# Timing of the deferred softmax-normalisation steps in the attention tail for the last head pair

A Trainium2 kernel in raw Bass for eight cores, reviewed for correctness before it was run.

## The reference

~~~python
import numpy as np
import jax
import jax.numpy as jnp
def _softmax(x, axis=-1):
    return jax.nn.softmax(x, axis=axis)
def _gelu(x):
    return jax.nn.gelu(x, approximate=True)
def _silu(x):
    return jax.nn.silu(x)
def _sigmoid(x):
    return jax.nn.sigmoid(x)
def _layernorm(x, axis=-1, eps=1e-5):
    m = jnp.mean(x, axis=axis, keepdims=True)
    v = jnp.var(x, axis=axis, keepdims=True)
    return (x - m) / jnp.sqrt(v + eps)
def _scatter_add(tgt, idx, src, axis=0):
    return tgt.at[idx].add(src)
def _segment_sum(src, seg, n):
    return jax.ops.segment_sum(src, seg, n)
kernel_name = 'mk_seq_preln_d1_jaxref_1024_a85a97'
def setup_inputs(seed: int = 0):
    np.random.seed(seed)
    _w = jnp.asarray
    def _L0_attn_setup():
        import jax, jax.numpy as jnp
        import numpy as np
        DIM = 1024
        NUM_HEADS = 16
        HEAD_DIM = DIM // NUM_HEADS
        SCALE = HEAD_DIM ** (-0.5)
        key = jax.random.key(seed)
        k1, k2, k3 = jax.random.split(key, 3)
        x = jax.random.normal(k1, (4, 2048, DIM), dtype=jnp.float32)
        w_qkv = jax.random.normal(k2, (DIM, 3 * DIM), dtype=jnp.float32) * DIM ** (-0.5)
        b_qkv = jnp.zeros((3 * DIM,), dtype=jnp.float32)
        w_proj = jax.random.normal(k3, (DIM, DIM), dtype=jnp.float32) * DIM ** (-0.5)
        b_proj = jnp.zeros((DIM,), dtype=jnp.float32)
        return {'x': x, 'w_qkv': w_qkv, 'b_qkv': b_qkv, 'w_proj': w_proj, 'b_proj': b_proj}
    _L0_attn_in = _L0_attn_setup()
    def _L0_ffn_setup():
        import jax, jax.numpy as jnp
        import numpy as np
        MANT_BITS = 8
        _PWL_X = jnp.linspace(-4.0, 4.0, 33, dtype=jnp.float32)
        _PWL_Y = 0.5 * _PWL_X * (1.0 + jax.lax.erf(_PWL_X / jnp.sqrt(jnp.float32(2.0))))
        def float2fix(x, mantissa_bits):
            s = jnp.float32(2.0 ** mantissa_bits)
            q = jnp.round(x * s) / s
            return x + jax.lax.stop_gradient(q - x)
        def pwlin_gelu_basic(x, mantissa_bits_in, mantissa_bits_out):
            xq = float2fix(x, mantissa_bits_in)
            y = jnp.interp(xq, _PWL_X, _PWL_Y)
            y = jnp.where(xq > 4.0, xq, jnp.where(xq < -4.0, jnp.float32(0.0), y))
            return float2fix(y, mantissa_bits_out)
        key = jax.random.key(seed)
        k_x, k_w1, k_b1, k_w2, k_b2 = jax.random.split(key, 5)
        dim, ff_dim = (1024, 4096)
        B, S = (32, 512)
        sc1 = 1.0 / np.sqrt(dim)
        sc2 = 1.0 / np.sqrt(ff_dim)
        return {'x': jax.random.normal(k_x, (B, S, dim), dtype=jnp.float32), 'w1': jax.random.uniform(k_w1, (dim, ff_dim), jnp.float32, -sc1, sc1), 'b1': jax.random.uniform(k_b1, (ff_dim,), jnp.float32, -sc1, sc1), 'w2': jax.random.uniform(k_w2, (ff_dim, dim), jnp.float32, -sc2, sc2), 'b2': jax.random.uniform(k_b2, (dim,), jnp.float32, -sc2, sc2)}
    _L0_ffn_in = _L0_ffn_setup()
    _d = {
        "L0_attn_x": _L0_attn_in["x"],
        "L0_attn_w_qkv": _L0_attn_in["w_qkv"],
        "L0_attn_b_qkv": _L0_attn_in["b_qkv"],
        "L0_attn_w_proj": _L0_attn_in["w_proj"],
        "L0_attn_b_proj": _L0_attn_in["b_proj"],
        "L0_ffn_w1": _L0_ffn_in["w1"],
        "L0_ffn_b1": _L0_ffn_in["b1"],
        "L0_ffn_w2": _L0_ffn_in["w2"],
        "L0_ffn_b2": _L0_ffn_in["b2"],
    }
    _x0 = _d["L0_attn_x"]
    _d["L0_attn_x"] = jax.random.normal(jax.random.fold_in(jax.random.key(seed), 1), (16, 2048, 1024), dtype=_x0.dtype)
    del _x0
    return _d
def reference(L0_attn_x, L0_attn_w_qkv, L0_attn_b_qkv, L0_attn_w_proj, L0_attn_b_proj, L0_ffn_w1, L0_ffn_b1, L0_ffn_w2, L0_ffn_b2):
    def _L0_attn_ref(x, w_qkv, b_qkv, w_proj, b_proj):
        import jax, jax.numpy as jnp
        import numpy as np
        DIM = 1024
        NUM_HEADS = 16
        HEAD_DIM = DIM // NUM_HEADS
        SCALE = HEAD_DIM ** (-0.5)
        b, n, c = x.shape
        qkv = x @ w_qkv + b_qkv
        qkv = qkv.reshape(b, n, 3, NUM_HEADS, HEAD_DIM)
        qkv = jnp.transpose(qkv, (2, 0, 3, 1, 4))
        q, k, v = (qkv[0], qkv[1], qkv[2])
        attn = jnp.einsum('bhqd,bhkd->bhqk', q, k) * SCALE
        attn = jax.nn.softmax(attn, axis=-1)
        out = jnp.einsum('bhqk,bhkd->bhqd', attn, v)
        out = jnp.transpose(out, (0, 2, 1, 3)).reshape(b, n, c)
        return out @ w_proj + b_proj
    def _L0_ffn_ref(x, w1, b1, w2, b2):
        import jax, jax.numpy as jnp
        import numpy as np
        MANT_BITS = 8
        _PWL_X = jnp.linspace(-4.0, 4.0, 33, dtype=jnp.float32)
        _PWL_Y = 0.5 * _PWL_X * (1.0 + jax.lax.erf(_PWL_X / jnp.sqrt(jnp.float32(2.0))))
        def float2fix(x, mantissa_bits):
            s = jnp.float32(2.0 ** mantissa_bits)
            q = jnp.round(x * s) / s
            return x + jax.lax.stop_gradient(q - x)
        def pwlin_gelu_basic(x, mantissa_bits_in, mantissa_bits_out):
            xq = float2fix(x, mantissa_bits_in)
            y = jnp.interp(xq, _PWL_X, _PWL_Y)
            y = jnp.where(xq > 4.0, xq, jnp.where(xq < -4.0, jnp.float32(0.0), y))
            return float2fix(y, mantissa_bits_out)
        h = jnp.einsum('bsd,df->bsf', x, w1) + b1
        h = float2fix(h, MANT_BITS)
        h = pwlin_gelu_basic(h, MANT_BITS, MANT_BITS)
        h = float2fix(h, MANT_BITS)
        out = jnp.einsum('bsf,fd->bsd', h, w2) + b2
        return float2fix(out, MANT_BITS)
    x = L0_attn_x
    x = x + _L0_attn_ref(_layernorm(x, axis=-1), L0_attn_w_qkv, L0_attn_b_qkv, L0_attn_w_proj, L0_attn_b_proj)
    x = x + _L0_ffn_ref(_layernorm(x, axis=-1), L0_ffn_w1, L0_ffn_b1, L0_ffn_w2, L0_ffn_b2)
    return x
~~~

## The kernel before

This version passed the check below.

Parts that the change does not touch are left out, as marked.

~~~python
import contextlib
import numpy as np
import concourse.bass as bass
import concourse.mybir as mybir
from concourse.bass_utils import run_bass_kernel_spmd
F32 = mybir.dt.float32
BF16 = mybir.dt.bfloat16
I32 = mybir.dt.int32
I16 = mybir.dt.int16
AF = mybir.ActivationFunctionType
ALU = mybir.AluOpType
AX = mybir.AxisListType
NSEQ = 2
S = 2048
D = 1024
FF = 4096
NDC = 8
NTT = 16
NPAIR = 8
NG = NSEQ * NPAIR
QB = 512
NQB = S // QB
NKT = S // 128
TB = 512
NB = NSEQ * S // TB
NHM = FF // 128
NHP = NHM // 2
SCALE = 64.0 ** -0.5
EPS = 1e-5
RSQ_MAGIC = 1597463007.0
GUARD = 60.0
class Sem:
    def __init__(self, es, nc, name):
        self.sem = es.enter_context(nc.semaphore(name))
# ... lines 35 to 38 left out
class Queue:
# ... lines 40 to 53 left out
    def do(self, toks, fn, inc=True):
        ws = self.waits(toks)
        tok = self.sem.bump(1) if inc else None
        self.items.append((ws, fn, self.sem.sem if inc else None, 1))
        return tok
    def dma(self, toks, sem, fn):
# ... lines 60 to 103 left out
def build():
    nc = bass.Bass("TRN2", target_bir_lowering=False, dynamic_dma_scratch_size=16384)
    def dram(name, shape, dt, kind):
        return nc.dram_tensor(name, shape, dt, kind=kind).ap()
# ... lines 108 to 125 left out
    with es:
        def sb(name, shape, dt, st=None):
            return (st or es).enter_context(nc.sbuf_tensor(name, shape, dt))
# ... lines 129 to 135 left out
        c025 = sb("c025", [128, 1], F32)
        gb = sb("gb", [128, NG], F32)
        gm = sb("gm", [128, 4], F32)
        gmb = sb("gmb", [128, 2], BF16)
# ... lines 140 to 151 left out
        pS = es.enter_context(nc.psum_tensor("pS", [128, 2, 1024], F32))
        pO = es.enter_context(nc.psum_tensor("pO", [128, 2, 512], F32))
        pF = es.enter_context(nc.psum_tensor("pF", [128, 2, 512], F32))
# ... lines 155 to 166 left out
        PT = sb("PT", [128, 6, 1024], BF16, esA)
# ... lines 168 to 239 left out
        def load_wv(s, nb):
            prev = wv_last.get((s, nb - 1) if nb else (s - 1, 1))
            wv_tok[(s, nb)] = gp.dma([prev], s_wv, lambda e, nb=nb: e.dma_start(
                out=wv[:],
# ... lines 244 to 252 left out
        def x_load(src, ring, after=(), by=None):
            k, fr = ring.take()
            by, on = (gp, s_xlg) if by is gp else (sy, s_xl)
            tok = by.dma([*fr, *after], on[k], lambda e, k=k, src=src: e.dma_start(out=xslot[k], in_=src))
            return k, tok
# ... lines 258 to 296 left out
        def ln_apply(k, r, toks, eng, ring=None):
            j, fr = xtr.take()
            if eng is sc:
                t = sc.do([*fr, *toks], lambda e: e.activation(
                    xntm[:, j, :], xslot[k], AF.Identity, bias=r[:, 1:2], scale=r[:, 0:1]))
            else:
                t = ve.do([*fr, *toks], lambda e: e.tensor_scalar(
                    xntm[:, j, :], xslot[k], r[:, 0:1], r[:, 1:2], ALU.mult, ALU.add))
# ... lines 305 to 312 left out
        def transposes(row, dst, dst_free, eng):
# ... lines 314 to 322 left out
            if eng is sc:
                t = sc.do([t, *dst_free], lambda e: e.copy(dst, src))
            else:
                t = ve.do([t, *dst_free], lambda e: e.tensor_copy(dst, src))
            fring.give(f, t)
# ... lines 328 to 336 left out
        def qk_tile(g, which, tb, eng):
# ... lines 338 to 350 left out
            if eng is sc:
                t = sc.do([t, t_const, att_last_qk.get(g - 3)], lambda e: e.activation(
                    dst[:, r, cols], fb[f], AF.Identity, bias=bias))
            else:
                t = ve.do([t, t_const, att_last_qk.get(g - 3)], lambda e: e.tensor_scalar(
                    dst[:, r, cols], fb[f], bias, None, ALU.add))
# ... lines 357 to 384 left out
        def qk_task(g):
            gt = []
            for which in (1, 0):
                for tb in range(4):
                    yield from qk_tile(g, which, tb, ve)
                    if which == 0 and g == NPAIR - 1:
                        load_xn(tb)
                at(2, lambda which=which: gt.append(guard_norm(which)))
            if 2 < g + 2 < NG:
                load_wqk(g + 2)
            at(7, lambda: guard(g, gt))
        def pe_last():
            return (pe.sem, pe.sem.n)
        def v_task(s, nb, tts):
            for tt in tts:
# ... lines 400 to 407 left out
                def ev(e, f=f, tt=tt):
                    return e.tensor_tensor(vt[nb][:, tt, :], fb[f], bvbc[:, nb * 512:(nb + 1) * 512], ALU.add)
                t = ve.do([t, t_later if nb else t_bv, free], ev)
                fring.give(f, t)
                v_tok[(s, nb, tt)] = t
                if tt == NTT - 1 and (s, nb) != (1, 1):
                    load_wv(*((s, 1) if nb == 0 else (1, 0)))
        s_sg = [sem("s_sg0"), sem("s_sg1")]
        s_xn = [sem(f"s_xn{i}") for i in range(4)]
# ... lines 417 to 464 left out
        proj_x = {}
        def load_pl(s, tt):
            if tt >= NTT:
                return
            i, fr = plring.take()
            by, on = (gp, s_plg) if s else (sy, s_pl)
            proj_pl[(s, tt)] = i, by.dma([*fr, *[att_store[(s * NPAIR + p, tt // 4)] for p in range(NPAIR)]], on[i],
                                         lambda e: e.dma_start(out=pl[:, i, :, :], in_=attd[s, tt]))
        def load_res(s, tt, ring):
            if tt >= NTT:
                return
            if s == 0:
                k, tx = x_load(x[0, tt * 128:(tt + 1) * 128, :], ring)
                def bias():
                    proj_x[(s, tt)] = k, gp.do([tx, t_later], lambda e: e.tensor_tensor(
                        xslot[k], xslot[k], bpbc[:], ALU.add))
                at(1, bias)
            else:
                proj_x[(s, tt)] = x_load(x1s[1, tt * 128:(tt + 1) * 128, :], ring, [xb_tok[tt]], gp)
        def proj_ahead(s, tts, ring):
            for tt in tts:
                load_pl(s, tt)
                load_res(s, tt, ring)
                yield
        def proj_task(s, tts, ring, banks, bring):
            late = []
            for tt in tts:
                row = tt * 128
                i, tl = proj_pl.pop((s, tt))
                for nb in range(2):
                    f, fr = bring.take()
                    cols = slice(nb * 512, (nb + 1) * 512)
                    for dc in range(NDC):
                        t = pe.do([*fr, tl, t_later], lambda e, dc=dc, f=f, i=i, cols=cols: e.matmul(
                            banks[f], pl[:, i, dc, :], wpj[:, dc, cols],
                            start=(dc == 0), stop=(dc == NDC - 1)), inc=(dc == NDC - 1))
                        if late and nb == 0 and dc in (3, 7):
                            late.pop(0)()
                        yield
                    k, tx = proj_x[(s, tt)]
                    t2 = ve.do([t, tx], lambda e, f=f, k=k, cols=cols: e.tensor_tensor(
                        xslot[k][:, cols], banks[f], xslot[k][:, cols], ALU.add))
                    bring.give(f, t2)
                plring.give(i, t)
                n = s * 16 + tt
                if s == 0:
                    st_tok[n] = ln_stats(k, st2[:, n, :], [t2])
                def store(n=n, k=k, t2=t2, row=row):
                    x1_tok[n] = sy.dma([t2], s_xs[k], lambda e: e.dma_start(
                        out=x1s[s, row:row + 128, :], in_=xslot[k]))
                    ring.give(k, x1_tok[n], st_tok.get(n))
                load_pl(s, tt + 3)
                if s == 0:
                    at(1, store)
                    at(2, lambda tt=tt: load_res(s, tt + 2, ring))
                else:
                    late += [store, lambda tt=tt: load_res(s, tt + 3, ring)]
            for fn in late:
                fn()
        xn2_tok = {}
        w1_last = {}
        rstd_tok = {}
        def ln2_rstd(b):
            sl = slice(4 * b, 4 * b + 4)
            rstd_tok[b] = yield from ln_rstd_parts(st2[:, sl, :], lnr[:, sl, :],
                                                   [st_tok[4 * b + i] for i in range(4)], 256.0)
        def ln2_load(n, ring):
            s, tt = divmod(n, NTT)
            return x_load(x1s[s, tt * 128:(tt + 1) * 128, :], ring, [x1_tok[n]], gp)
        def ln2_put(b, i, row):
            xn2_tok[(b, i)] = transposes(row, xn2[:, b % 2, :, i * 128:(i + 1) * 128],
                                         [w1_last.get(b - 2), *t_xext], ve)
        def ln2_block(b, ring):
            visits = [4 * b + i + 4 * u for i in range(4) for u in ((0, 2) if 2 <= b < 6 else (0,))]
            side = ln2_rstd(b + 1) if 2 <= b < NB - 1 else iter(())
            got, late = {visits[0]: ln2_load(visits[0], ring)}, None
            yield
            for i, n in enumerate(visits):
                if i + 1 < len(visits):
                    got[visits[i + 1]] = ln2_load(visits[i + 1], ring)
                k, tok = got.pop(n)
                if n // 4 == b:
                    if late is not None:
                        ln2_put(b, *late)
                    next(side, None)
                    late = (n % 4, ln_apply(k, lnr[:, n, :], [rstd_tok[b], tok], sc, ring))
                else:
                    st_tok[n] = ln_stats(k, st2[:, n, :], [tok])
                    ring.give(k, st_tok[n])
                yield
            all_of(side)
            ln2_put(b, *late)
        def ln2_task(b, eng, ring):
            s, tb = divmod(b, 4)
            all_of(ln2_rstd(b))
            t = rstd_tok[b]
            late = None
            def load(i):
                return x_load(x1s[s, tb * TB + i * 128:tb * TB + (i + 1) * 128, :], ring, [x1_tok[4 * b + i]])
            ahead = load(0)
            yield
            for i in range(5):
                if i < 4:
                    k, tok = ahead
                if i < 3:
                    ahead = load(i + 1)
                yield
                if late is not None:
                    ln2_put(b, i - 1, late)
                yield
                if i < 4:
                    late = ln_apply(k, lnr[:, 4 * b + i, :], [t, tok], eng, ring)
                    yield
        later = {}
        clock = [0]
        def at(dt, fn):
            later.setdefault(clock[0] + dt, []).append(fn)
        s_dl, s_db, s_rb = (sem(n) for n in ("s_dl", "s_db", "s_rb"))
        s_at = [sem(f"s_at{i}") for i in range(3)]
        exp_tok = {}
        sfree = [None, None]
        pfree = [None] * 6
        ofree = [None]
        tail_n = [0]
        tail_mul = [None] * 3
        rb_free = [None]
        kcount = [0]
        def emit_qk(g, qb, kts, base):
            s, p = divmod(g, NPAIR)
            r = g % 3
            for i, kt in enumerate(kts):
                n = base + i
                sl = n % 2
                need = [q_tok[(g, 0, qb)], q_tok[(g, 1, kt // 4)], sfree[sl]]
                pe.do(need, lambda e, kt=kt, sl=sl: e.matmul(
                    pS[:, sl, 0:512], kp[0:64, r, kt * 128:(kt + 1) * 128], qp[0:64, r, qb * QB:(qb + 1) * QB],
                    start=True, stop=True, skip_group_check=True), inc=False)
                t = pe.do([], lambda e, kt=kt, sl=sl: e.matmul(
                    pS[:, sl, 512:1024], kp[64:128, r, kt * 128:(kt + 1) * 128],
                    qp[64:128, r, qb * QB:(qb + 1) * QB], start=True, stop=True, skip_group_check=True))
                att_last_qk[g] = t
                pl_ = n % 6
                t = sc.do([t, gb_tok[g], pfree[pl_]], lambda e, sl=sl, pl_=pl_: e.activation(
                    PT[:, pl_, :], pS[:, sl, :], AF.Exp, bias=gb[:, g:g + 1], scale=SCALE))
                sfree[sl] = t
                exp_tok[(g, qb, kt)] = (t, pl_)
        def emit_pv(g, qb, kts):
            s, p = divmod(g, NPAIR)
            nb, h = divmod(2 * p, 8)
            got = [exp_tok.pop((g, qb, kt)) for kt in kts]
            for kt, (t, pl_) in zip(kts, got):
                need = [t, v_tok[(s, nb, kt)], ofree[0] if kt == 0 else None]
                for j in range(4):
                    c = (h + j % 2) * 64 + j // 2 * 32
                    pe.do(need, lambda e, kt=kt, pl_=pl_, j=j, c=c: e.matmul(
                        pO[32 * j:32 * j + 32, 0, :], vt[nb][:, kt, c:c + 32],
                        PT[:, pl_, j % 2 * 512:(j % 2 + 1) * 512], start=(kt == 0), stop=(kt == NKT - 1),
                        skip_group_check=True, tile_position=(0, 32 * j)), inc=False)
            for i in range(0, len(kts), 2):
                for j in range(4):
                    pl_ = got[i + j // 2][1]
                    t = pe.do([], lambda e, kt=kts[i], pl_=pl_, j=j: e.matmul(
                        pO[32 * j:32 * j + 32, 1, :], ones32[:],
                        PT[:, pl_, j % 2 * 512:(j % 2 + 1) * 512], start=(kt == 0), stop=(kt == NKT - 2),
                        skip_group_check=True, tile_position=(0, 32 * j)), inc=(j == 3))
                pfree[got[i][1]] = pfree[got[i + 1][1]] = t
            att_last_pv[(s, nb)] = t
            if kts[-1] == NKT - 1:
                emit_tail(g, qb, t)
        def emit_tail(g, qb, t_pv):
            s, p = divmod(g, NPAIR)
            n = tail_n[0]
            tail_n[0] += 1
            d, u, a = n % 2, n % 3, n % 3
            st = {}
            ve.do([t_pv, tail_mul[u]], lambda e: e.tensor_copy(ue[:, u, :], pO[:, 0, :]), inc=False)
            t = ve.do([de_free[0]], lambda e: e.tensor_copy(de[:], pO[:, 1, :]))
            ofree[0] = t
            for j in range(4):
                st["l"] = sy.dma([t, dn_free[0]], s_dl, lambda e, j=j: e.dma_start(
                    out=dn[:, j, :], in_=de[32 * j:32 * j + 1, :].rearrange("o (q c) -> o q c", c=32)))
            de_free[0] = st["l"]
            def step2():
                t = ve.do([st["l"]], lambda e: e.tensor_tensor(
                    dn[:, 0:2, :], dn[:, 0:2, :], dn[:, 2:4, :], ALU.add))
                t = ve.do([t], lambda e: e.reciprocal(dn[:, 0:2, :], dn[:, 0:2, :]))
                dn_free[0] = st["b"] = sy.dma([t], s_db, lambda e: e.dma_start(
                    out=denb[d].rearrange("h (q c) -> q h c", c=32), in_=dn[:, 0:2, :]))
            def step3():
                for i in range(2):
                    st["rb"] = sy.dma([st["b"], rb_free[0]], s_rb, lambda e, i=i: e.dma_start(
                        out=rb[64 * i:64 * i + 64, :], in_=denb[d].unsqueeze(1).broadcast_to((2, 32, 512))))
            def step4():
                t = ve.do([st["rb"], at_free[a]], lambda e: e.tensor_tensor(
                    att[:, a, :], ue[:, u, :], rb[:], ALU.mult))
                tail_mul[u] = rb_free[0] = t
                at_free[a] = att_store[(g, qb)] = sy.dma([t], s_at[a], lambda e: e.dma_start(
                    out=attd[s, 4 * qb:4 * qb + 4, :, p, :].rearrange("t q n -> q t n"),
                    in_=att[:, a, :].rearrange("q (t n) -> q t n", n=128)))
            at(7, step2)
            at(12, step3)
            at(19, step4)
        de_free = [None]
        dn_free = [None]
        at_free = [None] * 3
        def tick():
            for fn in later.pop(clock[0], []):
                fn()
            clock[0] += 1
        load_wv(0, 0)
        load_wqk(0)
        t_const = load_consts()
        s_wd = sem("s_wd")
        w1d_tok = [None]
        def cast_w1(hm):
            w1d_tok[0] = gp.dma([pe_last()], s_wd, lambda e: e.dma_start(
                out=w1d[hm].rearrange("q (c n) -> q c n", n=128),
                in_=w1[:, hm * 128:(hm + 1) * 128].rearrange("(c q) n -> q c n", q=128)))
        s_wd2 = sem("s_wd2")
        w2d_tok = [None]
        def cast_w2(c):
            w2d_tok[0] = gp.dma([pe_last()], s_wd2, lambda e: e.dma_start(out=w2d[c], in_=w2[c * 128:(c + 1) * 128, :]))
        x_got = {}
        def first_load(tt):
            if tt < NTT:
                x_got[tt] = x_load(x[0, tt * 128:(tt + 1) * 128, :], xring)
        first_tok = {}
        def first_stats(tt):
            k, tok = x_got[tt]
            first_tok[tt] = ln_stats(k, lnst[:, tt, :], [tok])
            if tt % 4 == 3:
                sl = slice(tt - 3, tt + 1)
                first_tok[tt // 4, "r"] = ln_rstd_sqrt(lnst[:, sl, :], lnr[:, sl, :], [first_tok[tt]])
        def first_apply(tt):
            row = ln_apply(x_got[tt][0], lnr[:, tt, :], [first_tok[tt // 4, "r"], x_got[tt][1]], sc, xring)
            first_load(tt + 8)
            return row
        for tt in range(4):
            first_load(tt)
        t_bv = sy.dma([], s_bv, lambda e: e.dma_start(out=bvbc[:, 0:512], in_=bqkv[2048:2560].partition_broadcast(128)))
        for tt in range(4, 8):
            first_load(tt)
        for tt in range(4):
            first_stats(tt)
        row = first_apply(0)
        for gi in range(5):
            for i in range(4 if gi < 4 else 0):
                tt = 4 * gi + i
                if tt + 4 < NTT:
                    first_stats(tt + 4)
                    if tt + 5 == NTT:
                        table(AF.Exp)
                if gi > 0:
                    all_of(v_task(0, 0, (tt - 4,)))
                late = row
                if tt + 1 < NTT:
                    row = first_apply(tt + 1)
                xn_tok[(0, tt)] = transposes(late, xn[:, :, tt * 128:(tt + 1) * 128], [], sc)
            if gi > 0:
                all_of(qk_tile(0, 1, gi - 1, sc))
                all_of(qk_tile(0, 0, gi - 1, sc))
        guard(0, [guard_norm(1), guard_norm(0)])
        gp.wait([x_got[NTT - 1][1]])
        load_wqk(1)
        load_wqk(2)
        t_later = load_later()
        s_w1 = [sem(f"s_w1{i}") for i in range(5)]
        s_w2 = sem("s_w2")
        w1ring = Ring(range(5))
        w1_tok = {}
        w2_tok = []
        w_over = []
        def load_w1(i):
            if i >= NB * NHM:
                return
            k, fr = w1ring.take()
            w1_tok[i] = (sy.dma([*fr, w1d_tok[0], *w_over], s_w1[k], lambda e, k=k, i=i: e.dma_start(
                out=w1s[:, k, :, :], in_=w1d[i % NHM].rearrange("q (c n) -> q c n", n=128))), k)
        def ffn_start():
            at(8, over)
            yield
        def over():
            w_over.extend([pe_last(), (ve.sem, ve.sem.n), (sc.sem, sc.sem.n), stg_tok[14], stg_tok[15]])
            for i in range(5):
                at(1 + 6 * i, lambda i=i: load_w1(i))
        def load_w2():
            c = len(w2_tok)
            if c < NHM:
                w2_tok.append(gp.dma([*w_over, w2d_tok[0], pe_last()], s_w2, lambda e: e.dma_start(
                    out=w2b[:, c, :], in_=w2d[c])))
        PAIR = 4 * NKT // 2
        lanes = [
            Lane([(0, 0), (8, 33), (24, 98), (6 * PAIR - 1, 608)],
                 [v_task(0, 0, range(12, 16)), qk_task(1), v_task(0, 1, range(0, 4)), qk_task(2), v_task(0, 1, range(4, 8)),
                  qk_task(3), v_task(0, 1, range(8, 12)), qk_task(4), v_task(0, 1, range(12, 16)),
                  qk_task(5), qk_task(6), qk_task(7)]),
            Lane([(PAIR // 2, 0), (6 * PAIR - 32, 70)], [ln1_task()]),
            Lane([(6 * PAIR + 3, 0), (8 * PAIR - 8, 192)], [v_task(1, 0, range(16)), qk_task(8)]),
        ]
        t_xext = []
        pe.wait([t for f, toks in fring.free if f > 1 for t in toks])
        fring.free = [(f, toks) for f, toks in fring.free if f < 2]
        for n in range(NG * PAIR):
            g, m = divmod(n, PAIR)
            qb, j = divmod(m, NKT // 2)
            if n >= PAIR and n % 6 == 0:
                c = (n - PAIR) // 6
                if c < NHM:
                    cast_w1(c)
                elif c < 2 * NHM:
                    cast_w2(c - NHM)
            if n == PAIR:
                t_b1 = ve.do([t_later], lambda e: e.tensor_scalar(b1t[:], b1t[:], 256.0, None, ALU.mult))
            if n == 6 * PAIR:
                t_xext = [t for k, toks in xring.free if k >= 4 for t in toks]
                xring.free = [(k, toks) for k, toks in xring.free if k < 4]
            if n == 8 * PAIR:
                def pj(*tts):
                    return proj_task(0, tts, xring, fb, fring)
                def proj_third():
                    load_pl(0, 2)
                    yield
                lanes.append(Lane([(8 * PAIR, 0), (NG * PAIR - 3, 576 + 256 + 6)], [
                    qk_task(9), proj_ahead(0, (0, 1), xring), proj_third(), qk_task(10), v_task(1, 1, range(0, 4)), pj(0),
                    qk_task(11), v_task(1, 1, range(4, 8)), pj(1),
                    qk_task(12), v_task(1, 1, range(8, 12)), pj(2), v_task(1, 1, range(12, 16)),
                    qk_task(13), pj(3, 4), qk_task(14), pj(5, 6), qk_task(15), ffn_start(),
                    pj(7, 8, 9, 10, 11, 12, 13, 14, 15), proj_ahead(1, (0, 1), xring)]))
            if n == 14 * PAIR + 8:
                lanes.append(Lane([(n, 0), (NG * PAIR - 5, 28)], [ln2_task(0, ve, xring), ln2_task(1, ve, xring)]))
            if w_over and n % 2 == 0:
                load_w2()
            emit_qk(g, qb, (2 * j, 2 * j + 1), 2 * n)
            tick()
            if n % 2:
                for lane in lanes:
                    lane.step(n)
                prev = (g, qb, range(2 * j - 2, 2 * j + 2))
            elif n:
                emit_pv(*prev)
        tick()
        emit_pv(*prev)
        all_of(proj_ahead(1, (2,), xring))
        table(AF.Gelu)
        t_att_sc = (sc.sem, sc.sem.n)
        s_b2 = sem("s_b2")
        oring = Ring([])
        for i in range(2):
            oring.give(i, ofree[0])
        t_b2 = []
        def load_b2():
            t = sy.dma([(ve.sem, ve.sem.n)], s_b2, lambda e: e.dma_start(
                out=b2bc[:], in_=b2.partition_broadcast(128)))
            t_b2.append(ve.do([t], lambda e: e.tensor_scalar(b2bc[:], b2bc[:], 256.0, None, ALU.mult)))
        n_tok = {}
        u_tok = {}
        nf_tok = {}
        gel_tok = {}
        m_tok = {}
        w2_last = {}
        w2_bank = {}
        xres = {}
        out_toks = {}
        t32_free = [None]
        def w1_step(k):
            b, hp = divmod(k, NHP)
            sl = k % 2
            nb3 = k % 3
            nts = []
            for h in range(2):
                hm = 2 * hp + h
                wt, wk = w1_tok[k * 2 + h]
                for dc in range(NDC):
                    t = pe.do([wt, n_tok.get(k - 2), *[xn2_tok[(b, i)] for i in range(4)], t_att_sc],
                              lambda e, dc=dc, h=h, wk=wk: e.matmul(
                                  pS[:, sl, h * 512:(h + 1) * 512], w1s[:, wk, dc, :], xn2[:, b % 2, dc, :],
                                  start=(dc == 0), stop=(dc == NDC - 1)), inc=(dc == NDC - 1))
                    yield
                w1ring.give(wk, t)
                w1_last[b] = t
                load_w1(k * 2 + h + 5)
                nt_ = sc.do([t, m_tok.get(k - 3), t_b1], lambda e, h=h, hm=hm: e.activation(
                    n16[:, nb3, h * 512:(h + 1) * 512], pS[:, sl, h * 512:(h + 1) * 512], AF.Identity,
                    bias=b1t[:, hm:hm + 1], scale=1.0))
                if h == 0 and k > 0:
                    gelu_step(k - 1)
            n_tok[k] = nt_
            if k > 0:
                act_step(k - 1)
            t = ve.do([nt_, m_tok.get(k - 2), gel_tok.get(k - 2)], lambda e: e.tensor_scalar(
                nf[:, k % 2, :], n16[:, nb3, :], -64, None, ALU.bitwise_and))
            u_tok[k] = ve.do([t], lambda e: e.tensor_scalar(
                n16[:, nb3, :], n16[:, nb3, :], 63, 2, ALU.bitwise_and, ALU.logical_shift_left))
            nf_tok[k] = t
        def gelu_step(k):
            sc.do([nf_tok[k], m_tok.get(k - 2)], lambda e: e.activation(
                g0[:, k % 2, :], nf[:, k % 2, :], AF.Gelu, bias=0.0, scale=1.0 / 256.0), inc=False)
            gel_tok[k] = sc.do([], lambda e: e.activation(
                g1[:, k % 2, :], nf[:, k % 2, :], AF.Gelu, bias=c025[:, 0:1], scale=1.0 / 256.0))
        def act_step(k):
            b, hp = divmod(k, NHP)
            i, nb3 = k % 2, k % 3
# ... lines 867 to 876 left out
        def w2_half(b, h):
            j, half = divmod((0, 2, 4, 6, 1, 3, 5, 7)[h] if b == NB - 1 and h < 8 else h, 2)
            tt, nb = divmod(j, 2)
            cols = slice(nb * 512, (nb + 1) * 512)
# ... lines 881 to 911 left out
        NST = NB * NHP
# ... lines 913 to 920 left out
        for k in range(NST + 18):
# ... lines 922 to 928 left out
            if hp == 0 and 0 < b < NB - 1:
                lanes.append(Lane([(k, 0), (k + NHP - 1, 9 if 2 <= b + 1 < 6 else 5)], [ln2_block(b + 1, lring)]))
            if k == NHP - 6:
                lanes.append(Lane([(k, 0), (k + 4, 4)], [ln2_rstd(2)]))
# ... lines 933 to 937 left out
            if k == 7:
                t_gbuf.extend(att_store[(NG - 1, qb)] for qb in range(NQB))
                load_b2()
            for lane in lanes:
# ... lines 942 to 1001 left out
~~~

## The change

Each attention tail copies the unnormalised output and row sums out of PSUM. It then runs three deferred steps: reciprocal of the sums, broadcast of the reciprocals through DRAM into `rb`, and the multiply and store to `attd`. For the last head pair the broadcast now comes 10 ticks and the multiply 14 ticks after the tail, instead of 12 and 19. The final attention stores are issued earlier, so the second sequence's projection and the FFN phase wait less for them.

~~~diff
--- before.py
+++ after.py
@@ -661,10 +661,10 @@
                 at_free[a] = att_store[(g, qb)] = sy.dma([t], s_at[a], lambda e: e.dma_start(
                     out=attd[s, 4 * qb:4 * qb + 4, :, p, :].rearrange("t q n -> q t n"),
                     in_=att[:, a, :].rearrange("q (t n) -> q t n", n=128)))
             at(7, step2)
-            at(12, step3)
-            at(19, step4)
+            at(12 if g < NG - 1 else 10, step3)
+            at(19 if g < NG - 1 else 14, step4)
         de_free = [None]
         dn_free = [None]
         at_free = [None] * 3
         def tick():
~~~

## The check

The check is the build for the chip, then a run in the instruction-level simulator with its race detector on. The run must end, and the outputs must be finite and agree with the reference within bounds. The ways it can end:

A. it passes
B. a data race: two accesses to the same memory (SBUF, PSUM or DRAM) that nothing orders, a PSUM bank conflict among them
C. a semaphore race: a wait that different increments can meet, or an increment or clear that is not ordered with a wait and can change what the wait sees
D. deadlock or hang: instructions wait on each other for ever, whether the build finds the cycle, the simulator stops, or the run times out
E. NaN or inf turns up in an output or on the way
F. wrong values: finite, but they differ from the reference by more than the check allows
G. a read of memory that was never written or still holds another tile's data, or an access out of bounds
H. the build refuses the kernel: no space, an operand or instruction that the hardware rules do not allow, or a check of the builder such as low-precision accumulation
I. the chip stops the program with an error

## The review, before the run

**Tick arithmetic.** `tick()` runs once per `n`. `emit_tail` is called after the tick at `n = 32g + 8qb + 8`, so tails are 8 ticks apart. Let T be the clock at the tail of (14,3), emitted at n = 480.

| tail | emitted | step2 | step3 | step4 |
|---|---|---|---|---|
| (14,2) | T-8 | T-1 | T+4 | T+11 |
| (14,3) | T | T+7 | T+12 | T+19 |
| (15,0) | T+8 | T+15 | T+18 | T+22 |
| (15,1) | T+16 | T+23 | T+26 | T+30 |
| (15,2) | T+24 | T+31 | T+34 | T+38 |
| (15,3) | T+32 | T+39 | T+42 | T+46 |

Under the old delays, step3 of (15,0) fell at T+20, one tick after step4 of (14,3). It now falls at T+18, one tick before.

**`rb` (single buffer), least trusted.** Writers are the two DMAs of `step3`, which wait on `[st["b"], rb_free[0]]`. The reader is the multiply in `step4`, which alone sets `tail_mul[u] = rb_free[0] = t`. `rb_free[0]` is read when `step3` runs.
- At T+18 it still holds the multiply of (14,2), emitted at T+11. The multiply of (14,3) does not exist yet.
- The DMAs of (15,0) may therefore overwrite all 128 partitions of `rb` while (14,3) still needs its reciprocals.
- The other wait, `st["b"]`, leads back to `step2` of (15,0). That sits on the vector queue before the multiply of (14,3), so it gives no order.
- The sync queue's order does not help either, because the later multiply is on another engine.
- The sync queue's order alone does not put the new DMAs behind the (14,3) broadcast's own writes either. The Trainium skill's DMA page says that two DMAs on one queue do not order each other's writes.

If the overwrite lands first, (14,3) is scaled by the sums of (15,0). Those are finite values, but the race exists whichever way the timing falls.

**`s_rb`.** Each tail adds 32. The multiply of (14,3) waits for its own total while the 32 of (15,0) may already be arriving. The same DMA page warns that two in-flight DMAs sharing a semaphore can satisfy the earlier wait. This is a second symptom of the same missing edge. The conflicting write of `rb` precedes its own increment, so a memory report is more likely to come first.

**Inside the last pair.** step3 of the next tail is at 8+10 = 18 and step4 of the present one is at 14. The `rb_free` chain is sound there. Only the boundary between g = 14 and g = 15 is inverted.

**Checked and found safe.**
- `dn` and `de`: step2 is unchanged, and `dn_free` and `de_free` are set before the next tail uses them.
- `denb[d]`: the rewrite by (15,1) at T+23 follows the multiply of (14,3) on the vector queue, which waits for the broadcast that read it. The rewrite by (15,2) at T+31 follows (15,0)'s multiply at T+22.
- `ue[:, u, :]`: three slots. The copy at T+24 waits `tail_mul[u]` from T+19.
- `att[:, a, :]`: three slots guarded by `at_free[a]`, whose store is emitted before the slot's next multiply.
- PSUM `pO`: `ofree[0]` is set when the tail is emitted and is unaffected.
- `att_store[(15, qb)]` is set earlier than before, so `load_pl` and `t_gbuf` cannot miss a key they found before.
- Deadlock: every token names an instruction already emitted, so the waits stay acyclic. Shorter gaps can only stall a queue.
- Shapes, dtypes, space and instruction forms are unchanged. No read precedes a first write of `rb`.

**Chances.** A 4%, B 72%, C 17%, D 1%, E 1%, F 4%, G 1%, H 0%, I 0%.

Forecast: B

## The result

The version failed with a semaphore race.

~~~text
SemaphoreRace: DVE (I-21089) waits for semaphore $161 s_rb >= 1920, which can be met by SP (I-960) (incremented it to 1904), SP (I-961) (incremented it to 1920) and also by SP (I-978) (incremented it to 1936), SP (I-979) (incremented it to 1952): on hardware the wait may pass after either.
~~~

## The repair

A later version passed the same check. Against the failing version:

~~~diff
--- before.py
+++ after.py
@@ -656,20 +656,20 @@
                         out=rb[64 * i:64 * i + 64, :], in_=denb[d].unsqueeze(1).broadcast_to((2, 32, 512))))
             def step4():
                 t = ve.do([st["rb"], at_free[a]], lambda e: e.tensor_tensor(
                     att[:, a, :], ue[:, u, :], rb[:], ALU.mult))
                 tail_mul[u] = rb_free[0] = t
                 at_free[a] = att_store[(g, qb)] = sy.dma([t], s_at[a], lambda e: e.dma_start(
                     out=attd[s, 4 * qb:4 * qb + 4, :, p, :].rearrange("t q n -> q t n"),
                     in_=att[:, a, :].rearrange("q (t n) -> q t n", n=128)))
             at(7, step2)
-            at(12 if g < NG - 1 else 10, step3)
-            at(19 if g < NG - 1 else 14, step4)
+            at(12, step3)
+            at(19 if g < NG - 1 else 16, step4)
         de_free = [None]
         dn_free = [None]
         at_free = [None] * 3
         def tick():
             for fn in later.pop(clock[0], []):
                 fn()
             clock[0] += 1
         load_wv(0, 0)
         load_wqk(0)
~~~

## Why

**The fault.** `rb` is a single buffer and `s_rb` is one semaphore shared by all tails. The token meant to guard them is `rb_free[0]`. `step3` reads it when it is emitted: `sy.dma([st["b"], rb_free[0]], s_rb, ...`. `step4` sets it when it is emitted: `tail_mul[u] = rb_free[0] = t`. The guard therefore works only if a tail's `step4` is emitted before the next tail's `step3`.

Tails are emitted 8 ticks apart, so the condition is: step4 delay of one tail ≤ 8 + step3 delay of the next. In a tie `tick()` runs the earlier tail's step first, because `at` appended it first.

- Before the change, 19 < 8 + 12 = 20 holds, by one tick.
- Inside the last pair after the change, 14 < 8 + 10 = 18 holds.
- From (14,3) to (15,0) after the change, 19 < 8 + 10 = 18 is false.

Let T be the clock at the tail of (14,3). The broadcast of (15,0) is emitted at T+18, while the multiply of (14,3) is emitted at T+19. At T+18 `rb_free[0]` still holds the multiply of (14,2), from T+11. The other wait, `st["b"]`, leads back to the vector work of `step2` of (15,0) at T+15. That comes earlier on the vector queue than the multiply at T+19. Nothing makes the new broadcast wait for that multiply, and no wait on its path is for the `s_rb` total of (14,3).

**The message.** Each `step3` issues two DMAs that add 16 each, so a tail adds 32 to `s_rb`. Pairs 0 to 14 give 15 × 4 = 60 tails, and 60 × 32 = 1920. The waiting DVE instruction is thus the multiply of (14,3). I-960 and I-961, which reach 1904 and 1920, are its own two broadcasts. I-978 and I-979, which reach 1936 and 1952, are those of (15,0). The check sees no order between the increments of the two pairs, so for it 32 counts from the later pair could lift the semaphore to 1920 in place of the earlier pair's.

**The repair.** The line `at(12, step3)` removes the fault. The broadcast of (15,0) moves to T+20, after the multiply at T+19, so `rb_free[0]` names that multiply. The DMAs of (15,0) then wait for an instruction that itself waited for `s_rb` at 1920, and their increments cannot meet that wait. The same edge keeps `rb` from being overwritten before it is read. This is a real cure and does not merely quieten the check.

The change of `step4` from 14 to 16 does not bear on the race. That delay applies only to g = 15, while the multiply that was overtaken belongs to g = 14 and keeps 19. Inside the last pair 16 < 20 holds, and 14 < 20 would hold as well. A version with 12 and 14 was not run. The value 16 keeps the four ticks between broadcast and multiply that the failing version had.

The later version still depends on this emission order, with one tick between T+19 and T+20, as the first version did.

**Not settled.** The missing edge also leaves a memory conflict on `rb`: the write of (15,0) against the read of (14,3). The tool reported the semaphore first. Whether it would also have reported that conflict, and in which order it checks the two, is not shown.

## On a chip

Harm is possible on a chip: the broadcast of (15,0) may overwrite `rb` before the multiply of (14,3) has read it. By the code, the multiply of (14,3) could then read the reciprocals of (15,0) and give finite wrong values with no error. How often the timing would allow it is not shown.

## The review in hindsight

The review named the cause and chose another letter. Its tick table put step3 of (15,0) at T+18 and step4 of (14,3) at T+19. It found that `rb_free[0]` was still the multiply of (14,2), and it described the shared `s_rb` total.

The step that went wrong was the ranking: "The conflicting write of `rb` precedes its own increment, so a memory report is more likely to come first." That looks only at the writer. The reader is the multiply, and `ve.do([st["rb"], at_free[a]], ...` puts its semaphore wait in front of its read of `rb`. At that instruction the ambiguous wait comes up before the read that would complete the conflict. The write-against-read conflict could still have been reported earlier, had the multiply been issued before the new broadcast, so the code alone did not force the order. It did give reason to put more than 17% on C, because case C's wording, "a wait that different increments can meet", is what the `s_rb` paragraph described. Multiplying out 60 × 32 = 1920 would have named the wait.

One line marked safe was not closed. The rewrite of `denb[d]` by (15,1) was ordered through the multiply of (14,3), "which waits for the broadcast that read it". That is the same wait the review had just called ambiguous, so in the failing version it does not prove the order.

## What to carry to other kernels

When a guard token is a variable read and set at emission time, a change of delay can invert set and read at the boundary between old and new delays, even if each side is sound alone. For a single buffer with staged steps, check that the last step of each trip is emitted before the next trip's first use, with each trip's own delays. Where the buffer is filled by DMAs on one shared semaphore, a lost buffer guard can also make the wait ambiguous, so weigh a semaphore race beside the memory race.
